# A change to a kernel

A Trainium2 kernel in Tile for eight cores. Each change is traced through the code before it is run; then its result is given, and at the end why.

## The inputs

From the reference program:

~~~python
kernel_name = 'mk_adj_preln_d2_adj_512_aa432c'
def setup_float32(seed: int = 0):
    np.random.seed(seed)
    _w = jnp.asarray
    def _rec_inputs():
        import jax
        import jax.numpy as jnp
        _gk = jax.random.key(0)
        x = -0.0003929 + 0.9999 * jax.random.normal(jax.random.fold_in(_gk, 1), (32, 512, 512), jnp.float32)
        _w = (1.0 + jnp.arange(512, dtype=jnp.float32)) ** -0.5
        _w = _w / _w.mean()
        _pij = jnp.clip(0.03125 * _w[:, None] * _w[None, :], 0.0, 1.0)
        _a = jax.random.uniform(jax.random.fold_in(_gk, 2), (32, 512, 512)) < _pij
        _a = jnp.logical_or(_a, jnp.eye(512, dtype=bool))
        _af = _a.astype(jnp.float32)
        _af = _af * jax.random.uniform(jax.random.fold_in(_gk, 3), (32, 512, 512), jnp.float32, 0.05, 1)
        adj = _af
        _nm = jnp.ones((32, 512), dtype=bool)
        nodemask = jnp.where(_nm, 1.0, 0.0).astype(jnp.float32)
        return x, adj, nodemask
    x, adj, nodemask = _rec_inputs()
    def _L0_gnn_setup():
        import jax, jax.numpy as jnp
        import numpy as np
        EPS = 1e-06
        key = jax.random.key(0)
        k1, k2, k3 = jax.random.split(key, 3)
        B, N, F, O = (8, 4096, 512, 512)
        x = jax.random.normal(k1, (B, N, F), dtype=jnp.float32)
        adj = jax.random.uniform(k2, (B, N, N), dtype=jnp.float32)
        W = jax.random.normal(k3, (O, 2 * F), dtype=jnp.float32) * (1.0 / np.sqrt(2 * F))
        return {'x': x, 'adj': adj, 'W': W}
    _L0_gnn_all = _L0_gnn_setup()
    _L0_gnn_in = {k: v for k, v in _L0_gnn_all.items() if k in ('W', )}
    del _L0_gnn_all
    def _L1_gnn_setup():
        import jax, jax.numpy as jnp
        import numpy as np
        B, N, IN_DIM, ATT_DIM = (2, 8192, 512, 512)
        key = jax.random.key(0)
        k1, k2, k3, k4 = jax.random.split(key, 4)
        X = jax.random.normal(k1, (B, N, IN_DIM), dtype=jnp.float32)
        adj = jax.random.uniform(k2, (B, N, N), dtype=jnp.float32)
        mask = jnp.ones((B, N), dtype=jnp.float32)
        Wqk = jax.random.normal(k3, (IN_DIM, 2 * ATT_DIM), dtype=jnp.float32) / np.sqrt(IN_DIM)
        Wv = jax.random.normal(k4, (IN_DIM, IN_DIM), dtype=jnp.float32) / np.sqrt(IN_DIM)
        return {'X': X, 'adj': adj, 'mask': mask, 'Wqk': Wqk, 'Wv': Wv}
    _L1_gnn_all = _L1_gnn_setup()
    _L1_gnn_in = {k: v for k, v in _L1_gnn_all.items() if k in ('Wqk', 'Wv', )}
    del _L1_gnn_all
    return {
        "x": x,
        "adj": adj,
        "nodemask": nodemask,
        "L0_gnn_W": _L0_gnn_in["W"],
        "L1_gnn_Wqk": _L1_gnn_in["Wqk"],
        "L1_gnn_Wv": _L1_gnn_in["Wv"],
    }
def setup_inputs():
    return {k: jnp.asarray(v).astype(jnp.bfloat16) for k, v in setup_float32(0).items()}
~~~

## The kernel

This version passes the check below.

~~~python
from concourse import bass, mybir
from concourse.masks import make_identity
from concourse.libnrt import PhysicalAddress, get_dma_mask_from_physical
from concourse.replica_groups import logical_to_physical_core_id
BF = mybir.dt.bfloat16
F32 = mybir.dt.float32
ACTF = mybir.ActivationFunctionType
ALU = mybir.AluOpType
NB = 4
C = 4
P = 128
N = 512
KB = 1024
ALL = ("core_a", "core_b", "hbm")
def input_shard_spec():
    return {
        "x": (ALL, None, None),
        "adj": (ALL, None, None),
        "nodemask": (ALL, None),
    }
def _sender_masks(arm):
    base = arm.logical - arm.logical % 8
    root = logical_to_physical_core_id(base)
    masks = [get_dma_mask_from_physical(logical_to_physical_core_id(base + r), root) for r in range(8)]
    return PhysicalAddress.from_phys(root), masks
def kernel(tc, ins, outs):
    from contextlib import ExitStack
    with ExitStack() as ctx:
        _kernel(ctx, tc, ins, outs[0])
def _kernel(ctx, tc, ins, out):
    nc = tc.nc
    x, adj, nodemask = ins["x"], ins["adj"], ins["nodemask"]
    w0, wqk, wv = ins["L0_gnn_W"], ins["L1_gnn_Wqk"], ins["L1_gnn_Wv"]
    inv_scale = float(N) ** -0.5
    const = ctx.enter_context(tc.sbuf_pool(name="const", bufs=1))
    keep = ctx.enter_context(tc.sbuf_pool(name="keep", bufs=1))
    big = ctx.enter_context(tc.sbuf_pool(name="big", bufs=1))
    sm = ctx.enter_context(tc.sbuf_pool(name="sm", bufs=2))
    psum = ctx.enter_context(tc.psum_pool(name="ps", bufs=7))
    psmall = ctx.enter_context(tc.psum_pool(name="pss", bufs=1))
    pid = nc.sync.partition_id()
    is0 = pid == 0
    Z = 56 * KB
    def early(shape, name, kb):
        return big.tile(shape, BF, name=name, offset=Z + kb * KB)
    w0t = early([P, 2 * C, N], "w0t", 0)
    wqkt = early([P, 2 * C, N], "wqkt", 8)
    xs = [early([P, C, N], f"x{b}", 16 + 4 * b) for b in range(NB)]
    ats = [keep.tile([P, C, N], BF, name=f"at{b}") for b in range(NB)]
    x1s = [keep.tile([P, C, N], BF, name=f"x1_{b}") for b in range(NB)]
    h1s = [keep.tile([P, C, N], BF, name=f"h1_{b}") for b in range(NB)]
    h1ts = [keep.tile([P, C * C, P], BF, name=f"h1t{b}") for b in range(NB)]
    wvs = const.tile([P, C, N], BF, name="wvs")
    m = const.tile([P, C, N], BF, name="m")
    maskr = const.tile([NB * C, P], BF, name="maskr")
    maskc = const.tile([P, NB * C], F32, name="maskc")
    nmask = const.tile([P, NB * C], F32, name="nmask")
    epsc = const.tile([P, 1], F32, name="epsc")
    nc.vector.memset(epsc[:], 1e-5)
    def dma_t(out_ap, in_ap):
        nc.sync.dma_start_transpose(out=out_ap, in_=in_ap)
    def rows_of(t, b):
        return t[b].rearrange("(c p) f -> p c f", p=P)
    def load_x(b):
        nc.sync.dma_start(out=xs[b][:], in_=rows_of(x, b))
    def load_adj(b):
        nc.sync.dma_start(out=h1s[b][:], in_=rows_of(adj, b))
    nc.scalar.dma_start(out=xs[0][:], in_=rows_of(x, 0))
    nc.scalar.preload_act_table_set("natural_log_exp_and_others")
    for d in (0, 2):
        for k in (0, C):
            dma_t(wqkt[:, k + d : k + d + 2, :], wqk[:, (k + d) * P : (k + d + 2) * P])
    dma_t(w0t[:, C:, :], w0[:, N:])
    load_x(1)
    load_adj(1)
    dma_t(w0t[:, :C, :], w0[:, :N])
    dma_t(ats[0][:], adj[0])
    load_x(2)
    identb = const.tile([P, P], BF, name="identb")
    make_identity(nc, identb[:])
    identf = const.tile([P, P], F32, name="identf")
    make_identity(nc, identf[:])
    ones = const.tile([P, 1], BF, name="ones")
    nc.vector.memset(ones[:], 1.0)
    warm = const.tile([P, N], BF, name="warm")
    nc.vector.memset(warm[:], 0.0)
    pw = psum.tile([P, N], F32, name="pw", tag="mm")
    for _ in range(10):
        nc.tensor.matmul(pw[:], warm[:, :P], warm[:], start=True, stop=True)
    def row_stats(src, mv, chunks):
        for c in chunks:
            st = sm.tile([P, 6], F32, name="st", bufs=4)
            nc.vector.bn_stats(out=st[:], in_=src[:, c, :])
            nc.vector.bn_aggr(out=mv[:, c, :], in_=st[:])
    def center_relu(src, mv, dst, c):
        nc.vector.tensor_scalar(
            out=dst[:, c, :], in0=src[:, c, :], scalar1=mv[:, c, 0:1], scalar2=0.0, op0=ALU.subtract, op1=ALU.max
        )
    def inv_std(mv, rs):
        nc.scalar.activation(rs[:], mv[:, :, 1], ACTF.Ln, bias=epsc[:])
        nc.scalar.activation(rs[:], rs[:], ACTF.Exp, scale=-0.5)
    def transpose(src, dst, i):
        pt = psum.tile([P, N], BF, name="pt", tag="mm")
        for f in range(C):
            nc.tensor.transpose(pt[:, f * P : (f + 1) * P], src[:, i, f * P : (f + 1) * P], identb[:])
        nc.scalar.copy(dst[:, i * C : (i + 1) * C, :], pt[:].rearrange("p (a b) -> p a b", a=C))
    hts, rdegs, rs0s, rs1s = {}, {}, {}, {}
    def inv_deg(b, deg):
        rdeg = rdegs[b] = sm.tile([P, C], F32, name="rdeg")
        nc.vector.tensor_scalar(out=deg[:], in0=deg[:], scalar1=1e-6, scalar2=None, op0=ALU.max)
        nc.vector.reciprocal(rdeg[:], deg[:])
    def prep0_first(m_tail):
        h = early([P, C, N], "h0", 32)
        ht = hts[0] = early([P, C * C, P], "ht0", 40)
        mv = sm.tile([P, C, 2], F32, name="mv")
        rs = rs0s[0] = sm.tile([P, C], F32, name="rs")
        for i in range(0, C, 2):
            pt = psum.tile([P, 2 * N], BF, name="pt0", tag="mm")
            for k in (i, i + 1):
                row_stats(xs[0], mv, [k])
                center_relu(xs[0], mv, h, k)
                half = pt[:, (k - i) * N : (k - i + 1) * N]
                for f in range(C):
                    nc.tensor.transpose(half[:, f * P : (f + 1) * P], h[:, k, f * P : (f + 1) * P], identb[:])
                nc.scalar.copy(ht[:, k * C : (k + 1) * C, :], half.rearrange("p (a b) -> p a b", a=C))
        inv_std(mv, rs)
        m_tail()
    def prep0(b):
        h = early([P, C, N], f"h{b}", 32 + 4 * (b % 2))
        ht = hts[b] = early([P, C * C, P], f"ht{b}", 40 + 4 * (b % 2))
        mv = sm.tile([P, C, 2], F32, name="mv")
        rs = sm.tile([P, C], F32, name="rs")
        deg = sm.tile([P, C], F32, name="deg")
        row_stats(xs[b], mv, range(C))
        inv_std(mv, rs)
        for c in range(C):
            a = h1s[b][:, c, :]
            if b == 1:
                nc.vector.reduce_sum(out=deg[:, c : c + 1], in_=a, axis=mybir.AxisListType.X)
            else:
                nc.scalar.activation(a, a, ACTF.Copy, accum_out=deg[:, c : c + 1])
        inv_deg(b, deg)
        nc.vector.tensor_mul(rs[:], rs[:], deg[:])
        if b == 1:
            for c in range(C):
                center_relu(xs[b], mv, h, c)
                nc.vector.tensor_scalar_mul(h[:, c, :], h[:, c, :], rs[:, c : c + 1])
        else:
            nb = sm.tile([P, C], F32, name="nb")
            nc.vector.scalar_tensor_tensor(
                out=nb[:], in0=mv[:, :, 0], scalar=-1.0, in1=rs[:], op0=ALU.mult, op1=ALU.mult
            )
            for c in range(C):
                nc.scalar.activation(
                    h[:, c, :], xs[b][:, c, :], ACTF.Relu, bias=nb[:, c : c + 1], scale=rs[:, c : c + 1]
                )
        dma_t(ht[:], h[:].rearrange("p c f -> p (c f)"))
    gs = {}
    def layer0_g(b):
        ht = hts[b]
        g = gs[b] = early([P, C, N], f"g{b}", 48 + 4 * (b % 2))
        scale = rdegs[b] if b else rs0s[b]
        for i in range(C):
            pg = psum.tile([P, N], F32, name="pg", tag="mm")
            for f in range(C):
                nc.tensor.matmul(pg[:], ht[:, i * C + f, :], w0t[:, C + f, :], start=f == 0, stop=f == C - 1)
            nc.scalar.activation(g[:, i, :], pg[:], ACTF.Copy, scale=scale[:, i : i + 1])
    def layer0_first():
        at, ht, g = ats[0], hts[0], gs[0]
        x1 = x1s[0]
        for i in range(C):
            po = psum.tile([P, N], F32, name="po", tag="mm")
            for f in range(C):
                nc.tensor.matmul(po[:], ht[:, i * C + f, :], w0t[:, f, :], start=f == 0, stop=f == C - 1)
            nc.scalar.activation(x1[:, i, :], po[:], ACTF.Copy, scale=rs0s[0][:, i : i + 1])
        pd = psmall.tile([P, C], F32, name="pd", tag="small")
        for i in range(C):
            for j in range(C):
                nc.tensor.matmul(
                    pd[:, i : i + 1], at[:, j, i * P : (i + 1) * P], ones[:], start=j == 0, stop=j == C - 1
                )
        deg = sm.tile([P, C], F32, name="deg")
        nc.vector.tensor_copy(deg[:], pd[:])
        inv_deg(0, deg)
        for i in range(C):
            pa = psum.tile([P, N], F32, name="pa", tag="mm")
            for j in range(C):
                nc.tensor.matmul(
                    pa[:], at[:, j, i * P : (i + 1) * P], g[:, j, :], start=j == 0, stop=j == C - 1
                )
            y = sm.tile([P, N], F32, name="y0")
            nc.vector.scalar_tensor_tensor(
                out=y[:], in0=pa[:], scalar=rdegs[0][:, i : i + 1], in1=x1[:, i, :], op0=ALU.mult, op1=ALU.add
            )
            nc.vector.scalar_tensor_tensor(
                out=x1[:, i, :], in0=y[:], scalar=0.0, in1=xs[0][:, i, :], op0=ALU.max, op1=ALU.add
            )
    def layer0(b):
        at, ht, g = ats[b], hts[b], gs[b]
        for i in range(C):
            po = psum.tile([P, N], F32, name="po", tag="mm")
            for f in range(C):
                nc.tensor.matmul(po[:], ht[:, i * C + f, :], w0t[:, f, :], start=f == 0, stop=False)
            for j in range(C):
                nc.tensor.matmul(po[:], at[:, j, i * P : (i + 1) * P], g[:, j, :], start=False, stop=j == C - 1)
            y = sm.tile([P, N], BF, name="y")
            nc.scalar.activation(y[:], po[:], ACTF.Relu, scale=rdegs[b][:, i : i + 1])
            nc.vector.tensor_add(x1s[b][:, i, :], y[:], xs[b][:, i, :])
    def prep1(b):
        h1 = h1s[b]
        mv = sm.tile([P, C, 2], F32, name="mv")
        rs = rs1s[b] = const.tile([P, C], F32, name=f"rs1_{b}")
        mr = sm.tile([P, C], F32, name="mr")
        row_stats(x1s[b], mv, range(C))
        for c in range(C):
            center_relu(x1s[b], mv, h1, c)
        inv_std(mv, rs)
        nc.vector.tensor_mul(mr[:], maskc[:, b * C : (b + 1) * C], rs[:])
        if b < 3:
            dma_t(h1ts[b][:], h1[:].rearrange("p c f -> p (c f)"))
        else:
            for c in range(C):
                transpose(h1, h1ts[b], c)
        for c in range(C):
            nc.gpsimd.tensor_scalar_mul(h1[:, c, :], h1[:, c, :], mr[:, c : c + 1])
    pqs = [psum.tile([P, N], F32, name="pq", tag="mm") for f in range(C)]
    def m_part(ds):
        for d in ds:
            for f in range(C):
                nc.tensor.matmul(
                    pqs[f][:], wqkt[:, d, f * P : (f + 1) * P], wqkt[:, C + d, :], start=d == 0, stop=d == C - 1
                )
    def m_tail():
        m_part([C - 1])
        for f in range(C):
            if f % 2:
                nc.scalar.copy(m[:, f, :], pqs[f][:])
            else:
                nc.vector.tensor_copy(m[:, f, :], pqs[f][:])
    def setup_mask():
        pm = psmall.tile([P, NB * C], BF, name="pm", tag="small")
        nc.tensor.transpose(pm[:], maskr[:], identb[0 : NB * C, 0 : NB * C])
        nc.vector.tensor_copy(maskc[:], pm[:])
        nc.vector.tensor_scalar_mul(nmask[:], maskc[:], -inv_scale)
    def send(cc, b, i, sems):
        o = os[b]
        n = len(sems)
        groups = [(1, 8)] if n == 1 else [(1, 4), (4, 8)]
        for arm in tc.SwitchCoreId([mybir.EngineType.Pool], n=128):
            root, masks = _sender_masks(arm)
            r = arm.logical % 8
            if r:
                sem = next(s for s, (lo, hi) in zip(sems, groups) if lo <= r < hi)
                cc.remote_dma(
                    recv[b][:, r - 1, i, :], o[:, i, :], remote_sem=sem, pid=root.pnc, routing_id=root.rid,
                    dma_engine_mask=masks[r],
                )
            else:
                if b + i == 0:
                    cc.wait_entry_barrier(synchronizes=[])
                for sem, (lo, hi) in zip(sems, groups):
                    cc.wait_inc(
                        sem, sum(k.bit_count() for k in masks[lo:hi]), acquire=[recv[b][:, lo - 1 : hi - 1, i, :]]
                    )
        rows = slice(i * P, (i + 1) * P)
        nc.sync.dma_start(out=out[b, rows, :], in_=o[:, i, :], cond=is0)
        for lo, hi in groups:
            nc.sync.dma_start(
                out=out[NB * lo + b : NB * hi : NB, rows, :].rearrange("r p f -> p r f"),
                in_=recv[b][:, lo - 1 : hi - 1, i, :],
                cond=is0,
            )
    os = {}
    def layer1(b, cc):
        x1, at, h1, h1t = x1s[b], ats[b], h1s[b], h1ts[b]
        nm = sm.tile([P, C], F32, name="nm")
        nc.vector.tensor_mul(nm[:], nmask[:, b * C : (b + 1) * C], rs1s[b][:])
        w = sm.tile([P, C], F32, name="w")
        pr = psmall.tile([1, N], F32, name="pr", tag="small")
        mn = sm.tile([1, 2], F32, name="mn")
        def to_row(i):
            nc.tensor.transpose(pr[:, i * P : (i + 1) * P], w[:, i : i + 1], identf[:])
        def v_part(i):
            pv = psum.tile([P, N], F32, name="pv", tag="mm")
            for f in range(C):
                nc.tensor.matmul(pv[:], h1t[:, i * C + f, :], wvs[:, f, :], start=f == 0, stop=f == C - 1)
            return pv
        for i in range(C):
            rows = slice(i * P, (i + 1) * P)
            pt = psum.tile([P, N], F32, name="pt1", tag="mm")
            for f in range(C):
                nc.tensor.matmul(pt[:], h1t[:, i * C + f, :], m[:, f, :], start=f == 0, stop=f == C - 1)
            ts = sm.tile([P, N], F32, name="ts", tag="y0")
            nc.scalar.copy(ts[:], pt[:])
            if i:
                to_row(i - 1)
            pa = psum.tile([P, N], F32, name="pa1", tag="mm")
            for j in range(C):
                nc.tensor.matmul(pa[:], at[:, j, rows], h1[:, j, :], start=j == 0, stop=j == C - 1)
            junk = sm.tile([P, N], BF, name="junk", bufs=1)
            nc.vector.scalar_tensor_tensor(
                out=junk[:], in0=ts[:], scalar=nm[:, i : i + 1], in1=pa[:], op0=ALU.mult, op1=ALU.mult,
                accum_out=w[:, i : i + 1],
            )
        nc.vector.tensor_reduce(out=mn[:, 0:1], in_=pr[:, : (C - 1) * P], axis=mybir.AxisListType.X, op=ALU.min)
        pvs = [v_part(0)]
        to_row(C - 1)
        nc.vector.tensor_reduce(out=mn[:, 1:2], in_=pr[:, (C - 1) * P :], axis=mybir.AxisListType.X, op=ALU.min)
        mx = sm.tile([1, 1], F32, name="mx")
        nc.vector.tensor_reduce(out=mx[:], in_=mn[:], axis=mybir.AxisListType.X, op=ALU.min)
        e = sm.tile([1, N], F32, name="e", bufs=1)
        z = sm.tile([1, 1], F32, name="z")
        nc.scalar.activation(e[:], pr[:], ACTF.Exp, bias=mx[:], scale=-1.0, accum_out=z[:])
        nc.vector.reciprocal(z[:], z[:])
        pvs += [v_part(i) for i in range(1, C)]
        pp = psmall.tile([P, C], F32, name="pp", tag="small")
        for i in range(C):
            nc.tensor.matmul(pp[:, i : i + 1], e[:, i * P : (i + 1) * P], z[:], start=True, stop=True)
        p = sm.tile([P, C], F32, name="p")
        nc.vector.tensor_mul(p[:], pp[:], rs1s[b][:])
        o = os[b] = keep.tile([P, C, N], BF, name="o", bufs=2)
        for i in range(C):
            nc.vector.scalar_tensor_tensor(
                out=o[:, i, :], in0=pvs[i][:], scalar=p[:, i : i + 1], in1=x1[:, i, :], op0=ALU.mult, op1=ALU.add
            )
            send(cc, b, i, cc.sems[b * C + i : b * C + i + 1] if b < NB - 1 else cc.sems[b * C + 2 * i :][:2])
    m_part(range(C - 1))
    prep0_first(m_tail)
    layer0_g(0)
    prep0(1)
    load_adj(2)
    dma_t(ats[1][:], adj[1])
    load_x(3)
    layer0_first()
    load_adj(3)
    dma_t(ats[2][:], adj[2])
    nc.sync.dma_start(out=maskr[:], in_=nodemask[:, :].rearrange("b (c p) -> (b c) p", p=P))
    nc.sync.dma_start(out=wvs[:], in_=wv[:, :].rearrange("(c p) d -> p c d", p=P))
    layer0_g(1)
    prep0(2)
    setup_mask()
    layer0(1)
    dma_t(ats[3][:], adj[3])
    layer0_g(2)
    prep1(0)
    prep0(3)
    layer0(2)
    layer0_g(3)
    prep1(1)
    prep1(2)
    layer0(3)
    fence = const.tile([P, 1], BF, name="fence")
    nc.gpsimd.tensor_copy(fence[:], h1ts[2][:, C * C - 1, P - 1 : P])
    recv = [big.tile([P, 7, C, N], BF, name=f"recv{b}", offset=28 * KB * b) for b in range(NB)]
    with tc.collective(
        replica_groups=[list(range(8))], shared_outs=[t[:] for t in recv], sems=(NB + 1) * C
    ) as cc:
        for b in range(NB):
            layer1(b, cc)
            if b == 0:
                prep1(3)
~~~

## The check

Each version is built for the chip and then run in the instruction-level simulator with its race detector on. The run must end, and the outputs must be finite and agree with the reference within bounds. A version can fail by a data race, a semaphore race, a deadlock, NaN or inf, wrong values, a read of memory that it has not written, or a refusal by the build. The simulator fills memory that was never written with NaN and refuses most reads of bytes that still belong to an earlier tile. Tile gives a tile its slot at its first write; tiles of one tag take their slots in the order in which the code first writes them, while other ready work may be reordered; a deadlock over slots is found when the kernel is built.

## Change 1, to the kernel above

~~~diff
--- before.py
+++ after.py
@@ -40,6 +40,7 @@
     psmall = ctx.enter_context(tc.psum_pool(name="pss", bufs=1))
     pid = nc.sync.partition_id()
     is0 = pid == 0
+    is0a = nc.scalar.partition_id() == 0
     Z = 56 * KB
     def early(shape, name, kb):
         return big.tile(shape, BF, name=name, offset=Z + kb * KB)
@@ -65,7 +66,8 @@
         nc.sync.dma_start(out=xs[b][:], in_=rows_of(x, b))
     def load_adj(b):
         nc.sync.dma_start(out=h1s[b][:], in_=rows_of(adj, b))
-    nc.scalar.dma_start(out=xs[0][:], in_=rows_of(x, 0))
+    for c in (0, 2):
+        nc.scalar.dma_start(out=xs[0][:, c : c + 2, :], in_=rows_of(x, 0)[:, c : c + 2, :])
     nc.scalar.preload_act_table_set("natural_log_exp_and_others")
     for d in (0, 2):
         for k in (0, C):
@@ -192,7 +194,7 @@
             nc.vector.scalar_tensor_tensor(
                 out=y[:], in0=pa[:], scalar=rdegs[0][:, i : i + 1], in1=x1[:, i, :], op0=ALU.mult, op1=ALU.add
             )
-            nc.vector.scalar_tensor_tensor(
+            nc.gpsimd.scalar_tensor_tensor(
                 out=x1[:, i, :], in0=y[:], scalar=0.0, in1=xs[0][:, i, :], op0=ALU.max, op1=ALU.add
             )
     def layer0(b):
@@ -263,7 +265,7 @@
                         sem, sum(k.bit_count() for k in masks[lo:hi]), acquire=[recv[b][:, lo - 1 : hi - 1, i, :]]
                     )
         rows = slice(i * P, (i + 1) * P)
-        nc.sync.dma_start(out=out[b, rows, :], in_=o[:, i, :], cond=is0)
+        nc.scalar.dma_start(out=out[b, rows, :], in_=o[:, i, :], cond=is0a)
         for lo, hi in groups:
             nc.sync.dma_start(
                 out=out[NB * lo + b : NB * hi : NB, rows, :].rearrange("r p f -> p r f"),
@@ -308,14 +310,17 @@
         nc.vector.tensor_reduce(out=mn[:, 1:2], in_=pr[:, (C - 1) * P :], axis=mybir.AxisListType.X, op=ALU.min)
         mx = sm.tile([1, 1], F32, name="mx")
         nc.vector.tensor_reduce(out=mx[:], in_=mn[:], axis=mybir.AxisListType.X, op=ALU.min)
-        e = sm.tile([1, N], F32, name="e", bufs=1)
+        e = sm.tile([1, N], BF, name="e", bufs=1)
         z = sm.tile([1, 1], F32, name="z")
         nc.scalar.activation(e[:], pr[:], ACTF.Exp, bias=mx[:], scale=-1.0, accum_out=z[:])
-        nc.vector.reciprocal(z[:], z[:])
-        pvs += [v_part(i) for i in range(1, C)]
+        zr = sm.tile([1, 1], BF, name="zr")
+        with nc.allow_low_precision("a factor of bf16 results"):
+            nc.vector.reciprocal(zr[:], z[:])
+        pvs += [v_part(i) for i in range(1, C - 1)]
         pp = psmall.tile([P, C], F32, name="pp", tag="small")
         for i in range(C):
-            nc.tensor.matmul(pp[:, i : i + 1], e[:, i * P : (i + 1) * P], z[:], start=True, stop=True)
+            nc.tensor.matmul(pp[:, i : i + 1], e[:, i * P : (i + 1) * P], zr[:], start=True, stop=True)
+        pvs.append(v_part(C - 1))
         p = sm.tile([P, C], F32, name="p")
         nc.vector.tensor_mul(p[:], pp[:], rs1s[b][:])
         o = os[b] = keep.tile([P, C, N], BF, name="o", bufs=2)
@@ -337,13 +342,15 @@
     nc.sync.dma_start(out=maskr[:], in_=nodemask[:, :].rearrange("b (c p) -> (b c) p", p=P))
     nc.sync.dma_start(out=wvs[:], in_=wv[:, :].rearrange("(c p) d -> p c d", p=P))
     layer0_g(1)
-    prep0(2)
+    with tc.high_priority():
+        prep0(2)
     setup_mask()
     layer0(1)
     dma_t(ats[3][:], adj[3])
     layer0_g(2)
     prep1(0)
-    prep0(3)
+    with tc.high_priority():
+        prep0(3)
     layer0(2)
     layer0_g(3)
     prep1(1)
~~~

### Trace

1. The diff, hunk by hunk.
- `is0a = nc.scalar.partition_id() == 0`: a second core-number value, held on the scalar engine.
- `xs[0]` load: one scalar-queue DMA becomes two, over chunks 0:2 and 2:4.
- `layer0_first`: the second `scalar_tensor_tensor` goes from vector to gpsimd. It touches `y` (tag `y0`, 2 slots), `xs[0]`, `x1s[0]`.
- `send`: the store of `o[:, i, :]` goes from the sync to the scalar queue, with `cond=is0a`.
- `layer1`: `e` becomes bf16, a new `zr` [1,1] bf16 holds the reciprocal, and `v_part(3)` moves behind the four `pp` matmuls (tags `mm`, 7 banks, and `small`, 1 bank).
- `prep0(2)` and `prep0(3)` run under `tc.high_priority()`. They touch `sm` tags `mv`, `rs`, `deg`, `nb`, `rdeg`, `st`, and the early regions at 32–48 KB.

2. The split load. For c=0 the destination is `xs[0][:, 0:2, :]` and the source `rows_of(x, 0)[:, 0:2, :]`, shape [128, 2, 512] on both sides. For c=2 it is chunks 2 and 3. The union is the old four chunks, with no overlap. `prep0_first` reads chunk 0, then 1, 2, 3 through `row_stats(xs[0], mv, [k])`. Could chunk 2 be read after only the first DMA has landed? The two DMAs may finish in any order, but each is a tracked write of the tile, and the reader's dependency is on the write covering its bytes. Partition dim 128 stays outermost. Every byte has a writer before its first reader.

3. The gpsimd instruction: `out=x1[:, i, :], in0=y[:], scalar=0.0, in1=xs[0][:, i, :]`. The Trainium skill's PSUM page bars GpSimd from PSUM. `y` comes from `sm`, `xs[0]` from `big`, `x1s[0]` from `keep`, all SBUF. The PSUM operand `pa` is read only by the first instruction, which remains on vector. Shapes are [128,512] throughout. The scalar is an immediate, and dtypes are fp32, bf16 and bf16 out. Whether this opcode is implemented on Pool is not stated by the Trainium skill; the same engine already runs `tensor_scalar_mul` here, which is no proof for the three-operand form. This leaves a small build risk.

4. Ordering around that instruction. At i=0 vector writes `y` slot 0 and reads `x1[:, 0, :]`; Pool then reads `y` and overwrites `x1[:, 0, :]`. This is now a cross-engine read-after-write on `y` and a write-after-read on `x1`, and both are tile accesses that get semaphores. At i=2 the third `y` takes slot 0 again; its vector write must follow Pool's read at i=0, which is carried by the tile release. At i=3 slot 1 repeats this. Later `prep1(0)` reads `x1s[0]` on vector, after Pool's write. Do Pool neighbours matter? The Trainium skill warns that the eight cores are not ordered by consecutive Pool instructions when one reads partitions another core wrote. Here each core reads only its own partitions, written by vector or DMA, and the four Pool outputs are different chunks.

Later Pool work is `prep1`'s multiplications, `fence` and `send`. None of these feeds `layer0_first`, so no cycle forms through Pool. The `recv` tiles start at byte 0 of `big` and run to 112 KB; `xs[0]`, at 72 KB, lies under them. Its new last reader is Pool instead of vector, and it precedes `prep1(0)`, whose result feeds all of `layer1(0)`. Remote writes wait on the entry barrier, and `fence` on the Pool queue reads `h1ts[2]`. Can an early Pool read of `xs[0]` on a receiving core still be in flight? `recv` is written on core 0. The old tiles' release also covers Pool.

5. The store on the scalar queue. The value `is0a` is obtained from `nc.scalar`, and the DMA is issued on `nc.scalar`, so the register and the instruction share an engine. ACT is an HWDGE issuer per the Trainium skill, so a plain bf16 copy is legal. Destination `out[b, rows, :]` for b=0..3 is rows 0–3 of the batch; the receiving stores write rows `NB * lo + b` from 4 upward. For lo=1, hi=8, b=0 these are 4, 8, ..., 28. Nothing overlaps across the two queues. `o` has bufs=2: at b=2 its slot returns from b=0, and the release counts the scalar DMA and the remote sends. Could the in-order scalar queue block on its own later work? The store waits on `o[:, i, :]`, a vector result from `pvs[i]`, `p` and `x1`. For b=0 `p` rests on `pp` and hence on `e`, an earlier scalar instruction. No store waits on a later activation.

6. `e`, `zr` and `pp`. The Exp writes bf16 `e` and fp32 `z` through `accum_out`. `zr` is written by `nc.vector.reciprocal(zr[:], z[:])` under `allow_low_precision`, before its first read. The matmul takes `e[:, i*128:(i+1)*128]` as [1,128] and `zr` as [1,1], both bf16 at partition 0, into fp32 `pp[:, i:i+1]`. No mixed-dtype pair occurs. Each of the four has `start=True` in the same bank; clearing bits keeps data, and every column has only one matmul. Rounding: about 2^-9 in `e` and the same in `zr`, so `p` moves below one percent. `p` scales a term whose weights sum to one over 512 nodes, added to `x1` of order one, and output is bf16. The loss is far below the output's size.

7. The move of `v_part(3)`. The `small` slot: `pr` is read last by Exp, then `pp` is written. TensorE reaches `pp` after pv 0–2 and waits for `e` and `zr`, neither of which depends on pv 3. Then pv 3 needs a seventh-or-lower `mm` bank. Live banks at that point are three `pv` plus any finishing `pt1` and `pa1`, whose readers (scalar copy, vector `junk`) need no pv. The list `pvs` is built by `append`, so `pvs[3]` exists before the `o` loop. Loop bounds check: `range(1, 3)` gives 1, 2, then 3.

8. Priority. Could hoisting `prep0(2)` take slots out of turn? `rdeg` is first written for b=1, b=0, then b=2; b=2 needs b=0's slot, whose last reader is in `layer0_first`, earlier in the code. `rs` for b=2 needs `rs0s[0]`, also ending there. For `prep0(3)`, `rdeg` needs b=1's slot, ended by `layer0(1)`, and `mv` must follow `prep1(0)`'s, which needs only `x1s[0]`. The regions h2/ht2 sit on h0/ht0, and h3/ht3 on h1/ht1, with all readers earlier in code. Every wait points backward, so priority changes timing without making a cycle. No PSUM tag is used inside `prep0`.

9. Weighing. No race, unwritten read or slot cycle was found. The riskiest new access is Pool's write of `x1[:, i, :]` from `y`, closed by both being SBUF tiles while `pa` remains with vector. The remaining doubts are the Pool form of that opcode and reordering under the new priority. The forecast is a pass.

Verdict before the run: it passes the check (chance of passing: 82 in 100).

### Result

The version was refused by the build.

~~~text
ValueError: I-368: Engine Pool is invalid for TensorScalarPtr instruction. Must be DVE. A scalar_tensor_tensor runs only on the Vector engine (DVE), and the compiler refuses the program. Use nc.vector.scalar_tensor_tensor
~~~

## Trying a fix

Steps 3 and 9 left this open as a build risk, the Pool form of the opcode. I-368 confirms it: a `scalar_tensor_tensor` runs only on DVE, and the changed line in `layer0_first` is the only `nc.gpsimd.scalar_tensor_tensor` printed. That line alone must return to `nc.vector`; a Pool replacement would need two instructions and an intermediate.

~~~diff
--- before.py
+++ after.py
@@ -195,5 +195,5 @@
                 out=y[:], in0=pa[:], scalar=rdegs[0][:, i : i + 1], in1=x1[:, i, :], op0=ALU.mult, op1=ALU.add
             )
-            nc.gpsimd.scalar_tensor_tensor(
+            nc.vector.scalar_tensor_tensor(
                 out=x1[:, i, :], in0=y[:], scalar=0.0, in1=xs[0][:, i, :], op0=ALU.max, op1=ALU.add
             )
~~~

With the call on `nc.vector`, no Pool instruction of the refused form is left, and `y`, `x1` and `xs[0]` are used as in the passing version. The refusal may have hidden a second fault: a bf16 `zr`, the second core-number value on the scalar queue, or slots under `tc.high_priority()`. Matmul dtypes agree and slot waits point backward, so a pass is likely. Chance of passing: 84 in 100.

The patched version passed the check.

The run confirms that returning the one call to `nc.vector` cures the fault: the patched version passed the check, though it was not run on a chip. It gives up the move of the rectify-and-add to Pool and keeps the other hunks, none of which was tested alone. "must return" says too much, since the same sentence of the try names another way: two Pool instructions, between which `y` could hold the rectified value. No run tested that split.

## Why change 1 failed

The rule comes from the message: the build accepts a `scalar_tensor_tensor` only on the Vector engine. Memory, shapes, dtypes and the immediate scalar do not enter into it. One such instruction on Pool is enough, and the loop emits four, for `i` from 0 to 3. In the passing kernel the same operation, with the same operands, was protected by its engine, `nc.vector`.

On a chip. The build refuses this version, so no program exists and nothing reaches a chip.

The trace in hindsight. Step 3 went wrong in its weighing. It raised the right question and named the three-operand form as the risk, then left this as "a small build risk", and step 9 forecast a pass. `tensor_scalar_mul` on Pool was rightly called no proof, yet nothing else supported legality.

The printed code gave a hint only: every `scalar_tensor_tensor` of the passing kernel is on `nc.vector`, while Pool gets single-tensor arithmetic and a copy. That placement proves no rule, but it left the changed line as the only use of the form on Pool. The limit itself had to be known from the build's engine rules.

Steps 2 and 5 to 8 found no fault in the other hunks. Step 8 says too much on one slot: `rs` for b=2 need not wait for `rs0s[0]`, because the `rs` of `prep0(1)` has its last reader inside `prep0(1)`. That slip has no part in the refusal. The patched version keeps the split load, the scalar-queue store, bf16 `e` and `zr`, the reordered `v_part` and the priorities, and it passed the check. Step 4 traced an ordering on Pool that the patched version no longer has, so the run says nothing about it.

To carry over. When a change moves an instruction to another engine, settle that this exact opcode exists there before tracing memory and order. `scalar_tensor_tensor` is accepted only on the Vector engine, even when all its operands are in SBUF and Pool already runs `tensor_scalar_mul`.
